# A change to a kernel

A Trainium2 kernel in raw Bass. Each change is traced through the code before it is run; then its result is given, and at the end why.

## The inputs

From the reference program:

~~~python
kernel_name = 'mk_xattn_ffn_d4_seqx_r4_d07c09'
~~~

The reference program's inputs, by name, type and shape:

~~~text
x: float32 [8, 256, 512]
ctx_1024: float32 [8, 256, 256]
fside_BxSx2_0: float32 [8, 256, 2]
mask_BxS2_bf1: bool [8, 256]
L0_xattn_Wq: float32 [512, 2048]
L0_xattn_Wk: float32 [256, 1024]
L0_xattn_Wv: float32 [256, 1024]
L0_xattn_Wo: float32 [2048, 512]
L0_ffn_router_logits: float32 [512, 8]
L0_ffn_gating_einsum: float32 [8, 2, 512, 512]
L0_ffn_linear: float32 [8, 512, 512]
L0_ffn_per_expert_scale: float32 [8]
L0_ffn_router_scale: float32 [512]
L1_xattn_Wq: float32 [512, 512]
L1_xattn_bq: float32 [512]
L1_xattn_Wk: float32 [256, 512]
L1_xattn_bk: float32 [512]
L1_xattn_Wv: float32 [256, 512]
L1_xattn_bv: float32 [512]
L1_xattn_Wkv_dca: float32 [256, 1024]
L1_xattn_bkv_dca: float32 [1024]
L1_xattn_qn_w: float32 [32]
L1_xattn_qn_b: float32 [32]
L1_xattn_kn_w: float32 [32]
L1_xattn_kn_b: float32 [32]
L1_xattn_kn_dca_w: float32 [32]
L1_xattn_kn_dca_b: float32 [32]
L1_xattn_Wo: float32 [512, 512]
L1_xattn_bo: float32 [512]
L1_ffn_W_up: float32 [2048, 512]
L1_ffn_W_gate: float32 [2048, 512]
L1_ffn_W_down: float32 [512, 2048]
L2_xattn_Wq: float32 [512, 512]
L2_xattn_Wkv: float32 [256, 1024]
L2_xattn_Wout: float32 [512, 512]
L2_xattn_bout: float32 [512]
L2_ffn_factors: float32 [8, 512, 512]
L2_ffn_bias: float32 [512]
L3_xattn_Wq: float32 [512, 2048]
L3_xattn_Wk: float32 [256, 2048]
L3_xattn_Wv: float32 [256, 2048]
L3_xattn_Wo: float32 [2048, 512]
L3_xattn_gq: float32 [128]
L3_xattn_gk: float32 [128]
L3_ffn_router_w: float32 [512, 16]
L3_ffn_router_b: float32 [16]
L3_ffn_expert_w: float32 [512, 512]
L3_ffn_expert_b: float32 [512]
~~~

## The kernel

This version passes the check below. Parts that the changes do not touch are left out, as marked.

~~~python
import concourse.bass as bass
from concourse import mybir
from concourse.alu_op_type import AluOpType as ALU
import numpy as np
ACT = mybir.ActivationFunctionType
AX = mybir.AxisListType
F32 = mybir.dt.float32
F32R = mybir.dt.float32r
BF16 = mybir.dt.bfloat16
I32 = mybir.dt.int32
U32 = mybir.dt.uint32
U8 = mybir.dt.uint8
NB, S, D, C = 8, 256, 512, 256
T = NB * S
NT = T // 128
NBLK = 39
NSIDE = 96 + 48 + 32
BASE = 16512
END = 229344
# ... lines 20 to 26 stand in the diff
    "cr": 32,
}
CHOICE = {"sorted": 33, "counts": 69, "chosen": 81}
CHOICE_ON = {"ctl": "gelu", "ctp": "hh", "cta": "down"}
CTX_ON = {"ctx2": "vd0"}
STACKS_ON = {"kw0": "moeu0", "kw1": "moeu1", "qw": "ht", "ra0": "up", "ra1": "xst", "rb0": "hh_turned", "rb1": "xs_turned", "sel": "n_hiq"}
BLOCKS = {"gelu": NBLK, "hh": NBLK, "down": NBLK}
CRANK, CBACK = (2, 5, 7), (4, 6, 8)
EXPERTS = {"raw0": 1408, "raw1": 1408, "xs0": 1664, "xs1": 1664, "n_hik": 96, "n_lok": 96, "n_ek": 39, "n_eq": 39, "x1": 304, "vd0": 16,
           "moeu0": 320, "moeu1": 304, "ht": 39, "hh_turned": 39, "up": 78, "xst": 39, "xs_turned": 39}
WIDE_0 = {"vh": 64}
NARROW_1 = {"n_qp": 16, "n_kp": 17, "n_vp": 16, "n_tq": 64, "n_tk": 64, "n_hiq": 32, "n_hik": 128, "n_loq": 32, "n_lok": 128,
            "n_eq": 103, "n_ek": 103, "n_st": 64, "n_sc": 64, "n_e": 64, "n_mx": 128, "n_pv": 32, "n_mt": 32, "n_mT": 32,
            "xs0": 1920, "xs1": 1920, "n_o": 32, "n_r": 96, "n_y": 16, "n_vv": 16, "n_xa": 16, "n_xb": 16, "n_sel": 10}
class Eng:
    def __init__(self, e):
        self.e, self.passed, self.base = e, {}, {}
# ... lines 44 to 46 left out
    def wait_ge(self, sem, value):
        if value > 0:
            value += self.base.get(sem.name, 0)
        if value > self.passed.get(sem.name, 0):
            self.passed[sem.name] = value
            self.e.wait_ge(sem, value)
# ... lines 53 to 58 left out
    def tt(self, out, a, b, op):
        return self.e.tensor_tensor(out, a, b, op)
# ... lines 61 to 98 left out
class Program:
    def __init__(self, nc, ins, out):
        self.nc, self.ins, self.out = nc, ins, out
        self.names = 0
        self.S = Sems(nc)
        for name, first in (CHOICE_ON | CTX_ON | STACKS_ON).items():
# ... lines 105 to 118 left out
        self.ones = self.sb("ones", [128, 128], F32)
# ... lines 120 to 130 left out
        self.OS = nc.dram_tensor("rows_out", (2 * T + 1, D), F32, kind="Internal").ap()
# ... lines 132 to 143 left out
    def fence(self, e, k):
        e.e.drain().then_inc(self.S["fence"], 1)
# ... lines 146 to 152 left out
        S = self.S
# ... lines 154 to 169 left out
    def pool_start(self, pool):
        S = self.S
        pool.e.memset(self.ident[:], 0.0).then_inc(S["const"], 1)
        pool.wait_ge(S["const"], 1)
        pool.e.affine_select(out=self.ident[:], in_=self.ident[:], compare_op=ALU.not_equal, fill=1.0,
                             base=0, pattern=[[-1, 128]], channel_multiplier=1).then_inc(S["const"], 1)
        pool.e.memset(self.mhalf[:], -0.5).then_inc(S["const"], 1)
    def dve_start(self, dve):
        S = self.S
        dve.e.memset(self.ones[:], 1.0).then_inc(S["dve_one"], 1)
# ... lines 180 to 184 left out
    def consts(self, e):
        e.wait_ge(self.S["const"], 3)
        e.wait_ge(self.S["dve_one"], ONE["ones"])
    def dve_stat(self, dve, n, t):
        S = self.S
# ... lines 190 to 195 left out
        S = self.S
# ... lines 197 to 199 left out
        S = self.S
# ... lines 201 to 208 left out
    def dve_ln_low(self, dve, n, t):
        S = self.S
        tok = slice(128 * t, 128 * t + 128)
        src = self.banks[t % 2][:].rearrange("p (c n) -> p c n", c=4)
        dve.wait_ge(S["xh"], ln_at(n, t))
        dve.tt(self.XL[:, :, tok], src, self.XH[:, :, tok].bitcast(F32), ALU.subtract).then_inc(S["xl"], 1)
# ... lines 215 to 225 left out
        S = self.S
# ... lines 227 to 238 left out
        S = self.S
# ... lines 240 to 249 left out
    def act_ln(self, act, n, t):
        S = self.S
# ... lines 252 to 257 left out
        src = self.banks[t % 2][:].rearrange("p (c n) -> p c n", c=4)
        act.wait_ge(S["ln_turned"], ln_at(n, t))
        act.acopy((self.XH if n in LN_SPLIT else self.XF)[:, :, tok], src).then_inc(S["xh"], 1)
# ... lines 261 to 271 left out
        S = self.S
# ... lines 273 to 275 left out
        S, x = self.S, self.late_row(n, t)
# ... lines 277 to 289 left out
    def pe_late(self, pe, n, t, U0):
        S, z, x = self.S, self.late_bank(t), self.late_row(n, t)
# ... lines 292 to 295 left out
        elif t == 9:
            if n == 7:
                pe.wait_ge(S["kl3"], 64)
            else:
                pe.wait_ge(S["k0"], 128)
# ... lines 301 to 307 left out
        S, tok = self.S, slice(128 * t, 128 * t + 128)
# ... lines 309 to 311 left out
        S, tok = self.S, slice(128 * t, 128 * t + 128)
# ... lines 313 to 455 left out
            sb("onesb", [1, 128], BF16)
            sb("mu8", [128, T], U8)
            sb("anym", [128, NB], F32)
            sb("nm", [128, NT], F32)
            sb("mrow", [128, T], BF16)
# ... lines 461 to 471 left out
            sb("gqk", [128, 1], F32)
# ... lines 473 to 485 left out
    def side_done(self, e, n):
        S, kind = self.S, self.side_load(n)[0]
        if kind == "part":
            e.wait_ge(S["n_lok"], n - 47)
# ... lines 490 to 496 left out
        S, w = self.S, self.W[0]
        kind = self.side_load(n)[0]
# ... lines 499 to 509 left out
    def act_side(self, act, n):
        S, w = self.S, self.W[0]
        kind, raw = self.side_load(n)[0], w["sraw"][:, n % 2, :]
        if kind != "factor":
            act.wait_ge(S[f"raw{n % 2}"], 16 * (n // 2 + 1))
        if kind == "part":
            act.wait_ge(S[f"xs{n % 2}"], 32 * ((n - 48) // 2))
            act.acopy(w["shi"][:, n % 2, :], raw).then_inc(S["n_hik"], 1)
        if kind == "size":
            act.act(raw, raw, ACT.Abs, accum_out=self.s48[:, n:n + 1]).then_inc(S["size"], 1)
    def pool_side(self, pool, n):
        S, w = self.S, self.W[0]
        kind, raw = self.side_load(n)[0], w["sraw"][:, n % 2, :]
        if kind == "part":
            pool.wait_ge(S["n_hik"], n - 47)
            pool.wait_ge(S[f"xs{n % 2}"], 32 * ((n - 48) // 2))
            pool.tt(w["slo"][:, n % 2, :], raw, w["shi"][:, n % 2, :].bitcast(F32), ALU.subtract).then_inc(S["n_lok"], 1)
# ... lines 527 to 541 left out
        S, w, l0 = self.S, self.W[L], L == 0
# ... lines 543 to 559 left out
        S, w = self.S, self.W[L]
# ... lines 561 to 568 left out
        S, w = self.S, self.W[L]
# ... lines 570 to 575 left out
        S, w = self.S, self.W[3]
# ... lines 577 to 580 left out
        S, w = self.S, self.W[3]
# ... lines 582 to 584 left out
        S, w, b = self.S, self.W[3], u % 8
# ... lines 586 to 588 left out
        S, w, b = self.S, self.W[3], u % 8
# ... lines 590 to 592 left out
        S, w, l0 = self.S, self.W[L], L == 0
# ... lines 594 to 596 left out
        for step, g in self.wide_steps(L):
# ... lines 598 to 621 left out
    def pool_wide(self, pool, L):
        S, w, l0 = self.S, self.W[L], L == 0
        n = 0 if l0 else 6
        for step, u in self.wide_steps(L):
# ... lines 626 to 645 left out
            if step == "scale":
                pool.wait_ge(S["dve_one"], ONE["evar"])
                self.rsqrt(pool, self.W["e"]["sm"][:, 2, :], self.W["e"]["sm"][:, 1, :]).then_inc(S["pool_one"], 1)
# ... lines 649 to 651 left out
    def pe_wide(self, pe, L):
        S, w, l0, banks = self.S, self.W[L], L == 0, self.banks
# ... lines 654 to 657 left out
        for step, u in self.wide_steps(L):
            U = U0 + u if step != "out" else U0 + u[0]
            if step == "ln":
                if u >= 4:
# ... lines 662 to 666 left out
                    elif l0:
                        pe.wait_ge(S["k0"], 2 * v + 2)
# ... lines 669 to 809 left out
    def act_wide(self, act, L):
        S, w, l0, banks = self.S, self.W[L], L == 0, self.banks
# ... lines 812 to 818 left out
        for step, u in self.wide_steps(L):
# ... lines 820 to 857 left out
            if step == "late":
# ... lines 859 to 862 left out
                act.acopy(w["KH"][:], kk, scale=w["gqk"][:, 0:1]).then_inc(S["kh"], 1)
                act.wait_ge(S["qs"], u + 1)
                act.acopy(w["QH"][:], banks[0][:].rearrange("p (h n) -> p h n", h=2)).then_inc(S["qh"], 1)
            if step == "scores":
# ... lines 867 to 876 left out
                if l0 and u < 63:
                    c = 256 * ((u + 1) % 8)
                    for qt in range(2):
                        act.wait_ge(S["exp"], 4 * U + 2 * qt + 2)
                        act.acopy(banks[2 + qt][:].rearrange("p (h n) -> p h n", h=2),
                                  w["mrow"][:, c:c + 256].unsqueeze(1).to_broadcast([128, 2, 256])).then_inc(S["seed"], 1)
# ... lines 883 to 895 left out
            if l0 and step == "proj" and u == 49:
                act.wait_ge(S["dve_one"], ONE["erl"])
                act.acopy(w["rhl"][:, :, 0:8], w["rl"][:]).then_inc(S["act_one"], 1)
    def dve_mask(self, dve):
        S, w = self.S, self.W[0]
        dve.wait_ge(S["load_a"], ONE["mask"])
        dve.red(w["anym"][:], w["mu8"][:].rearrange("p (b s) -> p b s", b=NB), ALU.max).then_inc(S["dve_one"], 1)
        dve.ts(w["mrow"][:], w["mu8"][:], 1.0, 1e30, ALU.subtract, ALU.mult).then_inc(S["dve_one"], 1)
        dve.e.memset(w["onesb"][:], 1.0).then_inc(S["dve_one"], 1)
    def dve_wide(self, dve, L):
        S, w, l0, banks = self.S, self.W[L], L == 0, self.banks
# ... lines 907 to 911 left out
        if not l0:
            dve.wait_ge(S["load_a"], ONE["gqk_in"])
            dve.tt(w["gqk"][:], w["gq"][:, 0:1], w["gq"][:, 1:2], ALU.mult).then_inc(S["dve_one"], 1)
        for step, u in self.wide_steps(L):
# ... lines 916 to 926 left out
            if step == "proj":
                j, k = u % 2, banks[1]
                if l0:
                    dve.wait_ge(S["vh"], u + 1)
                    dve.tt(w["KL"][:, 0, :], k[:, 0:256], w["KH"][:, 0, :].bitcast(F32), ALU.subtract).then_inc(S["k0"], 1)
                    v = k[:, 256:512].rearrange("p (t n) -> p t n", t=2)
                    dve.tt(w["VL"][:, j, :, :], v, w["VH"][:, j, :, :].bitcast(F32), ALU.subtract).then_inc(S["k0"], 1)
# ... lines 934 to 949 left out
                else:
                    qst = w["qst"]
                    dve.wait_ge(S["q2"], u + 1)
# ... lines 953 to 959 left out
            if step == "late":
                kk = banks[1][:].rearrange("p (h n) -> p h n", h=2)
                dve.wait_ge(S["kh"], u + 1)
                dve.stt(w["KL"][:], kk, w["gqk"][:, 0:1], w["KH"][:].bitcast(F32), ALU.mult, ALU.subtract).then_inc(S["kl3"], 1)
# ... lines 964 to 979 left out
            if step == "norm":
# ... lines 981 to 983 left out
                if l0:
                    dve.wait_ge(S["n"], self.wide_n(L, u, 1))
                    dve.ts(w["rc"][:, j, :], w["rc"][:, j, :], w["anym"][:, b:b + 1], None, ALU.mult).then_inc(S["n"], 1)
# ... lines 987 to 1065 left out
    def expert_tiles(self):
        base = self.arena
# ... lines 1068 to 1123 left out
        sb("gl", [128, 512], F32)
        sb("h", [128, 2, 512], F32)
        sb("os", [128, 2, 512], F32)
        self.W["e"] = w
    FFN1 = ["L1_ffn_W_up", "L1_ffn_W_gate", "L1_ffn_W_down"]
    def sp_experts(self, sp):
        S, w = self.S, self.W["e"]
        sp.dma(w["esc"][:], self.bcast(self.ins["L0_ffn_per_expert_scale"])).then_inc(S["load_b"], 16)
        EI = w["EI"]
        for step, j in self.block_steps():
            if step in ("wup", "wdown"):
                if j == 0:
                    sp.wait_ge(S["dve_one"], ONE["first"])
                    ex = sp.e.value_load(w["one"][0:1, 0:1], min_val=0, max_val=7)
                    bu, ch = 0, None
                else:
                    sp.wait_ge(S["dve_one"], ONE["known"])
# ... lines 1141 to 1158 left out
    def pool_experts(self, pool):
        S, w = self.S, self.W["e"]
        pool.e.iota(w["i8f"][:], [[1, 8]], base=0, channel_multiplier=0, allow_small_or_imprecise_dtypes=True)
        pool.e.iota(w["jio"][:], [[1, 40]], base=0, channel_multiplier=0, allow_small_or_imprecise_dtypes=True).then_inc(S["pool_one"], 1)
        pool.wait_ge(S["pe_one"], ONE["elt"])
        pool.e.memset(w["tri"][:], 1.0).then_inc(S["pool_one"], 1)
        pool.wait_ge(S["pool_one"], ONE["tri"] - 1)
        pool.e.affine_select(out=w["tri"][:], in_=w["tri"][:], compare_op=ALU.is_gt, fill=0.0, base=0,
                             pattern=[[1, 128]], channel_multiplier=-1).then_inc(S["pool_one"], 1)
        pool.e.iota(w["io"][:], [[1, 128]], base=0, channel_multiplier=0, allow_small_or_imprecise_dtypes=True)
        pool.e.iota(w["ic"][:], [[1, 2 * NT]], base=0, channel_multiplier=0, allow_small_or_imprecise_dtypes=True)
        pool.e.iota(w["pc"][:], [[1, 1]], base=1, channel_multiplier=1, allow_small_or_imprecise_dtypes=True).then_inc(S["pool_one"], 1)
        pool.wait_ge(S["pool_one"], ONE["places"] - 1)
        pool.copy(w["iob"][:], w["io"][:])
        pool.copy(w["jb"][:], w["jio"][:])
        pool.copy(w["icb"][:], w["ic"][:]).then_inc(S["pool_one"], 1)
        pool.wait_ge(S["dve_one"], ONE["tokens"])
        for i in range(2):
            pool.wait_ge(S[f"xs{i}"], 32 * 48 + 8 * NT)
        for step, j in self.block_steps():
# ... lines 1179 to 1182 left out
            if step == "lower":
                pool.wait_ge(S["back"], 16 * j)
                pool.wait_ge(S["os"], j + 1)
                pool.e.indirect_dma_start(self.OS, bass.IndirectOffsetOnAxis(w["row"][:, j:j + 1], 0), w["os"][:, j % 2, :],
                                          None).then_inc(S["back"], 16)
# ... lines 1188 to 1193 left out
    def pe_logits(self, pe, k, n, w, m, U0, lg):
        S, z, tok = self.S, self.banks[2 + k % 2], slice(512 * k, 512 * k + 512)
        if k == 0:
            pe.wait_ge(S["dve_one"], ONE["erlo" if n == 1 else "crl"])
# ... lines 1198 to 1205 left out
        S, w = self.S, self.W["e"]
        act.wait_ge(S["lz"], k + 1)
        act.acopy(w["lgT"][:, 512 * k:512 * k + 512], self.banks[2 + k % 2][0:16, :]).then_inc(S["lg"], 1)
    def pe_experts(self, pe):
        S, w, banks = self.S, self.W["e"], self.banks
# ... lines 1211 to 1215 left out
        z, oa = banks[2], w["OA"][:].rearrange("p t e -> p (t e)")
        pe.wait_ge(S["dve_one"], ONE["oa"])
        pe.wait_ge(S["pool_one"], ONE["tri"])
        pe.mm(z[:, 0:128], w["tri"][:], oa)
        pe.mm(z[:, 128:256], self.ones[:], oa).then_inc(S["pe_one"], 1)
        for i in range(2 * NT):
            pe.wait_ge(S["dve_one"], ONE["eoh"] + i // NT)
# ... lines 1223 to 1225 left out
        for step, j in self.block_steps():
# ... lines 1227 to 1238 left out
            if step == "upper":
                if j == 0:
                    bu = 0
                else:
                    pe.wait_ge(S["dve_one"], ONE["known"])
# ... lines 1244 to 1256 left out
            if step == "gates":
                pe.wait_ge(S["dve_one"], ONE["eow"])
# ... lines 1259 to 1268 left out
            if step == "lower":
                z = banks[6 + j % 2]
                pe.wait_ge(S["ht"], j + 1)
                pe.wait_ge(S["os"], j - 1)
# ... lines 1273 to 1284 left out
    def act_experts(self, act):
        S, w, banks = self.S, self.W["e"], self.banks
        sm = w["sm"]
        act.wait_ge(S["dve_one"], ONE["edl"])
        act.act(sm[:, 4, :], sm[:, 3, :], ACT.Exp).then_inc(S["act_one"], 1)
        for step, j in self.block_steps():
# ... lines 1291 to 1294 left out
            if step == "upper":
                act.wait_ge(S["up"], 2 * j + 1)
                act.wait_ge(S["hh"], j)
                act.act(w["gl"][:], banks[2][:], ACT.Gelu_apprx_tanh).then_inc(S["gelu"], 1)
# ... lines 1299 to 1305 left out
        S, sm = self.S, self.W["e"]["sm"]
# ... lines 1307 to 1312 left out
    def dve_experts(self, dve):
        S, w, banks = self.S, self.W["e"], self.banks
# ... lines 1315 to 1321 left out
        dve.wait_ge(S["pool_one"], ONE["ers"])
# ... lines 1323 to 1334 left out
        dve.wait_ge(S["pool_one"], ONE["iota"])
# ... lines 1336 to 1393 left out
        dve.wait_ge(S["pool_one"], ONE["places"])
# ... lines 1395 to 1397 left out
        dve.wait_ge(S["dve_one"], ONE["eplace"])
# ... lines 1399 to 1465 left out
        for step, j in self.block_steps():
# ... lines 1467 to 1470 left out
            if step == "upper":
# ... lines 1472 to 1474 left out
                dve.tt(w["h"][:, j % 2, :], banks[3][:], w["gl"][:], ALU.mult).then_inc(S["hh"], 1)
# ... lines 1476 to 1479 left out
            if step == "lower":
                dve.wait_ge(S["down"], j + 1)
                dve.wait_ge(S["back"], 16 * (j - 1))
                dve.ts(w["os"][:, j % 2, :], banks[6 + j % 2][:], w["gate"][:, j:j + 1], None, ALU.mult).then_inc(S["os"], 1)
# ... lines 1484 to 1501 left out
    def bcast(self, src):
        n = int(np.prod(src.shape))
        return src.rearrange("(a n) -> a n", a=1).to_broadcast([128, n])
    PLACES = {
        1: {"st": (-4, 1, 5.5, 9), "s": (-11, -9.5, -7.5, -3.5), "pv": (6, 16), "div": (10, 18), "mt": (-8.5, 0),
            "k0": (-32.5, -24), "k1": (-32.5, -24), "q0": (-28, -19), "q1": (-27.5, -19), "q2": (-23, -14),
            "k2": (-21, -19.5), "q3": (-20.5, -12), "k3": (-16.5, -9), "kp": -72.5, "kb": -72, "ksq": -67.5, "kst": -67,
            "ksc": -60.5, "qp": (-67, -65.5), "qb": -63.5, "qsq": -61.5, "qst": -59, "qsc": -52, "vp": -21.5, "vb": -21,
            "out": (48.5, 51.5), "add": 54, "make": 30, "stat": 95.5, "gl": -116.5, "ga": -94, "gn": -82.5, "gt": -74,
            "rows1": (-0.5, 4.5, 7, 7, 3.5), "q1st": (0.5, 0, 9, 7, 4), "qsc1": (-3, 6, 8, 4, 1.5),
            "k1st": (17, -1.5, 11.5, 8, 4), "low1": (-7.5, -7.5), "lowq1": (-20, -4)},
        2: {"ps": (1, 3, 5, 7, 9, 11, 13, 15), "st": (0, 2, 4, 6, 8, 10, 12, 14),
            "s": (-12, -10, -8, -6, -4, -2, 0, 2), "pv": (5, 9, 13, 17), "div": (11, 18.5), "mt": (-5, 3),
            "kp": -69, "krd": -68.5, "krp": -66, "qp": (-65, -65), "qrd": -64.5, "qrp": -62,
            "kt": -57, "kl": -56, "kw": -51.5, "qt": -49, "ql": -48, "qw": -43.5, "rk": (-18, -15), "rq": (-17.5, -14.5),
# ... lines 1517 to 1522 stand in the diff
            places.setdefault(place, []).append((kind, a))
        def first(kind, n):
            for shift, kinds in (("rows1", "gl ga gn gt"), ("q1st", "qp qb qsq qst qrd qrp"), ("qsc1", "qsc"),
                                 ("k1st", "kp kb ksq kst ksc krd krp"), ("low1", "k0 k1 k2 k3"), ("lowq1", "q0 q1 q2 q3"),
                                 ("kt1", "kt kl kw"), ("qt1", "qt ql qw")):
                if kind in kinds.split() and n < len(at.get(shift, ())):
                    return at[shift][n]
            return 0
        for p in range(2 * NB):
            base = 16 * p
            for kind in ("st", "s", "pv", "div") if L == 1 else ("st", "ps", "s", "pv", "div"):
                for u, place in enumerate(at[kind]):
                    put(base + place, kind, len(at[kind]) * p + u)
            for i in range(2):
                put(base + at["mt"][i], "mt", (p, i))
                for kind in ("rk", "rq") if L == 2 else ():
                    put(base + at[kind][i], kind, (p, i))
                for kind in ("k0", "k1", "k2", "k3", "q0", "q1", "q2", "q3") if L == 1 else ():
                    put(base + at[kind][i] + first(kind, 2 * p + i), kind, (p // 2 * 2 + i, p % 2))
        for t in range(NT):
            for i in range(2):
                if L == 1 or t > 1:
                    put(16 * t + at["qp"][i] + first("qp", t), "qp", (t, i))
                put(16 * t + at["out"][i], "out", (t, i))
            for kind in (("gl", "ga", "gn", "gt", "kp", "kb", "ksq", "kst", "ksc", "qb", "qsq", "qst", "qsc", "vp", "vb", "add", "stat") if L == 1 else
                         ("kp", "krd", "krp", "qrd", "qrp", "vp", "vb", "add", "stat", "kt", "kl", "kw", "qt", "ql", "qw")):
                if not (t < 2 and kind in (("kp", "kb", "ksq", "kst", "ksc") if L == 1 else self.EARLY)):
                    put(16 * t + at[kind] + first(kind, t), kind, t)
        order = ("mix make gl ga gn gt st ps s pv out kp qp vp add kb qb vb krd qrd div krp qrp ksq qsq kst qst ksc qsc "
                 "mt k2 q2 k3 q3 k0 q0 k1 q1 kt qt kl ql kw qw rk rq stat").split()
        if L == 2:
            put(16 * 15, "mix", 0)
        else:
            put(16 * 15 + at["make"], "make", 0)
# ... lines 1557 to 1563 stand in the diff
        w["before6"], w["before7"], w["rope"], w["stack"], w["turn"] = {}, {}, {}, {}, {}
        last6 = last7 = None
        if L == 2:
            w["rope"] = {("k", 0): 0, ("k", 1): 1, ("q", 0): 2, ("q", 1): 3}
        for chain in (("kb", "kst", "ksc"), ("qb", "qst", "qsc")) if L == 1 else ():
            done = [kind[-2:] for kind, a in w["steps"] if kind in chain]
            assert done == ["kb", "st", "sc"] * (len(done) // 3) or done == ["qb", "st", "sc"] * (len(done) // 3)
        for kind, a in w["steps"]:
            if kind in ("qp", "out"):
# ... lines 1573 to 1575 left out
            if kind in ("kp", "qp", "vp", "out") and not self.early_query(L, kind, a):
# ... lines 1577 to 1588 left out
    def narrow_tiles(self, L):
        l1 = L == 1
        H, HD = (16, 32) if l1 else (32, 16)
# ... lines 1592 to 1629 left out
            sb("om", [128, 16], F32)
# ... lines 1631 to 1683 left out
    def pe_key(self, pe, kind, t, z):
        S, w = self.S, self.W[1]
        if kind == "size":
            pe.wait_ge(S["tscale"], 1)
            pe.mm(z[:, 0:3], self.ones[:], self.W["t"]["s3"][:, 0, :]).then_inc(S["pe_one"], 1)
# ... lines 1689 to 1699 left out
    def wait_key(self, e, kind, t):
        if kind == "size":
            e.wait_ge(self.S["tscale"], 2)
        elif kind == "dv":
            e.wait_ge(self.S["dve_one"], ONE["vdd"])
        else:
            e.wait_ge(self.S["dk1"], 4 * self.k_no(1, kind, t) + 1)
    def dve_key_out(self, dve, kind, t, z):
        S, w = self.S, self.W[1]
# ... lines 1709 to 1726 left out
        if kind == "k":
            keys = w["bkv"][:].rearrange("p (h e d) -> p h e d", e=2, d=32)
            dve.wait_ge(S["cen1"], 59)
            if t >= 4:
                dve.wait_ge(S["n_lok"], w["stack"]["k", (t - 4, 1)] + 1)
# ... lines 1732 to 1743 left out
        S, ki = self.S, self.k_no(1, kind, t)
# ... lines 1745 to 1748 left out
        S, st, ki = self.S, self.W[1]["st"], self.k_no(1, kind, t)
# ... lines 1750 to 1754 left out
        S, st, ki = self.S, self.W[1]["st"], self.k_no(1, kind, t)
# ... lines 1756 to 1758 left out
        S, st, ki = self.S, self.W[1]["st"], self.k_no(1, kind, t)
# ... lines 1760 to 1763 left out
        S, w, ki = self.S, self.W[1], self.k_no(1, kind, t)
# ... lines 1765 to 1772 left out
    def sp_dca(self, sp, i):
        S, w = self.S, self.W[1]
# ... lines 1775 to 1781 left out
        if i == 1:
            sp.wait_ge(S["dve_one"], ONE["vdd"])
# ... lines 1784 to 1807 left out
        S, w = self.S, self.W[2]
# ... lines 1809 to 1812 left out
        S, w = self.S, self.W[2]
# ... lines 1814 to 1819 left out
        S = self.S
# ... lines 1821 to 1828 left out
        S, w = self.S, self.W[2]
# ... lines 1830 to 1843 left out
        S, w = self.S, self.W[2]
# ... lines 1845 to 1861 left out
        S, b, i = self.S, t // 2, t % 2
# ... lines 1863 to 1868 left out
        S, w = self.S, self.W[2]
# ... lines 1870 to 1877 left out
    def stack_views(self, L, kind, t, hh):
        w = self.W[L]
        d = w["HD"]
        if kind == "q":
            src = self.queries(L, t)[:, 2 * hh:2 * hh + 2, :].rearrange("p c (h d) -> p c h d", d=d)
            v = w["stq"][:].rearrange("p (c h s d) -> p c h s d", c=2, s=4, d=d)
            return src, [v[:, :, :, s, :] for s in range(4)]
        src = w["cb"][t % 4][:, 256 * hh:256 * hh + 256].rearrange("p (h d) -> p h d", d=d)
        v = w["stk"][:, t % 2, :].rearrange("p (h s d) -> p h s d", s=4, d=d)
        return src, [v[:, :, s, :] for s in (0, 2, 1, 3)]
# ... lines 1888 to 1890 left out
        S, (kind, t) = self.S, use
# ... lines 1892 to 1895 left out
        if kind in ("kp", "qp") and L == 2:
# ... lines 1897 to 1904 left out
        S, (kind, a) = self.S, use
# ... lines 1906 to 1915 left out
    def wait_rows(self, e, L, kind, t):
        S = self.S
        if L == 2:
            e.wait_ge(S["rp2"], self.W[L]["rope"][kind, t] + 1)
        elif kind == "q":
            e.wait_ge(S["pq1"], 3 * t + 3)
        else:
            e.wait_ge(S["pk1"], 3 * self.k_no(L, kind, t) + 3)
            if t % 2:
                e.wait_ge(S[f"os{t // 2 % 2}"], 16 * (t // 4 + 1))
# ... lines 1926 to 1937 left out
    def sp_narrow_early(self, sp):
        S, w = self.S, self.W[1]
        sp.wait_ge(S["os"], 12)
# ... lines 1941 to 1947 left out
        S, w, l1 = self.S, self.W[L], L == 1
# ... lines 1949 to 1960 left out
    def sp_narrow(self, sp, L):
        S, w, l1 = self.S, self.W[L], L == 1
        back = self.OS[1:2 * T + 1, :].rearrange("(k t p) d -> t p k d", k=2, p=128)
        if not l1:
# ... lines 1965 to 1967 left out
            for first in (48, 112):
                sp.dma(keys[first:first + 4], sel.to_broadcast([4, 4, 1024])).then_inc(S["sel"], 16)
        for step, a in w["steps"]:
            if step == "gl":
                sp.wait_ge(S["gsum"], 3 * (a - 2) + 1)
                sp.dma(w["gt"][:, a % 2, :, :], back[a]).then_inc(S[f"x{2 + a % 2}"], 16)
                if a == 1:
                    self.sp_narrow_load(sp, 1)
            if step == "mt":
                p, k = a
                sp.wait_ge(S["n_mT"], 2 * p + k + 1)
                src = w["mT"][:, k, :].bitcast(F32)
                dst = w["qT"][:, p % 2, 4 * k:4 * k + 4, :].bitcast(F32)
                if l1:
                    sp.dma(dst[96:104], src.unsqueeze(1).to_broadcast([8, 4, 256])).then_inc(S[f"xs{k}"], 16)
                else:
                    sp.dma(dst[48:52], src[0:4].unsqueeze(1).to_broadcast([4, 4, 256])).then_inc(S[f"xs{k}"], 16)
                    sp.dma(dst[112:116], src[4:8].unsqueeze(1).to_broadcast([4, 4, 256])).then_inc(S[f"xs{k}"], 16)
            if step in ("kw", "qw"):
                self.sp_parts(sp, step[0], a)
            if step in ("rk", "rq"):
                self.sp_stacks(sp, step[1], *a)
            if step == "mix":
# ... lines 1991 to 1997 stand in the diff
                self.sp_make_early(sp)
            if step == "ksc" and a % 2:
                b = a // 2
                sp.wait_ge(S["pk1"], 3 * (a + 1) + 3)
                sp.dma(w["cb"][a % 4][112:128, :], self.DC[16 * b:16 * b + 16, 0:512]).then_inc(S[f"os{b % 2}"], 16)
    def sp_make_early(self, sp):
        S, w = self.S, self.W["t"]
# ... lines 2005 to 2008 left out
    def pool_ones(self, pool, x, first, c):
        S = self.S
        for a in range(2):
# ... lines 2012 to 2014 left out
            n = int(np.prod(x.shape[3:-1]))
            pool.e.affine_select(out=x[:, a], in_=x[:, a], compare_op=ALU.not_equal, fill=1.0, base=-first,
                                 pattern=[[-1, 4], [0, n], [1, d]] if n > 1 else [[-1, 4], [1, d]], channel_multiplier=0
# ... lines 2018 to 2023 stand in the diff
    def pool_narrow(self, pool, L):
        S, w, l1 = self.S, self.W[L], L == 1
        k = 16 if l1 else 32
        part = lambda x: x.bitcast(F32).rearrange("p (h s d) -> p h s d", s=4, d=w["HD"])[:, :, 3, :]
        if l1:
            pool.e.memset(part(w["stq"][:]), 0.0)
            x = [part(w["stk"][:, i, :]) for i in range(2)]
# ... lines 2031 to 2033 left out
            pool.e.affine_select(out=x[1], in_=x[0], compare_op=ALU.is_ge, fill=0.0, base=111, pattern=[[0, 8], [0, 32]],
                                 channel_multiplier=-1)
            pool.e.affine_select(out=w["tmp"][:], in_=w["tmp"][:], compare_op=ALU.is_ge, fill=0.0, base=-112, pattern=[[0, 8], [0, 32]],
                                 channel_multiplier=1).then_inc(S["n_sel"], 1)
# ... lines 2038 to 2043 stand in the diff
            pool.wait_ge(S["n_sel"], 1)
            pool.e.affine_select(out=sel, in_=sel, compare_op=ALU.not_equal, fill=1.0, base=0,
# ... lines 2046 to 2079 stand in the diff
            if step == "qst":
                pool.wait_ge(S["dq1"], 4 * t + 3)
                self.rsqrt(pool, w["st"][:, 1, :], w["st"][:, 0, :]).then_inc(S["pq1"], 1)
            if step == "qsc" and t >= 2:
# ... lines 2084 to 2113 left out
    def pe_narrow(self, pe, L):
        S, w, l1, banks = self.S, self.W[L], L == 1, self.banks
# ... lines 2116 to 2120 left out
        for step, t in w["steps"]:
# ... lines 2122 to 2136 left out
            if step == "qp":
# ... lines 2138 to 2142 left out
                if i == 0:
                    self.wait_projected(pe, L, ("qp", t - 1) if self.early_query(L, step, t) else w["before6"][step, t])
# ... lines 2145 to 2161 left out
            if step in ("k2", "k3", "q2", "q3"):
                q, i = step[0] == "q", step[1] == "3"
                m = w["stack"][step[0], t]
                pe.wait_ge(S["pool_one"], ONE["ready1" if l1 else "ready2"])
                pe.wait_ge(S["n_loq" if q else "n_lok"], m + 1)
# ... lines 2167 to 2198 left out
            if step == "pv":
# ... lines 2200 to 2204 left out
                pe.wait_ge(S["pool_one"], ONE["ready1" if l1 else "ready2"])
# ... lines 2206 to 2242 left out
        S, w = self.S, self.W[2]
# ... lines 2244 to 2246 left out
    def act_narrow(self, act, L):
        S, w, l1, banks = self.S, self.W[L], L == 1, self.banks
        U, SC = w["U"], w["SC"]
        z7 = banks[7][:].rearrange("p (c n) -> p c n", c=4)
        for step, t in w["steps"]:
            if step == "ln":
                self.act_ln(act, 4, t)
            if step == "gt":
                if t >= 8:
                    act.wait_ge(S["n_loq"], max(w["stack"]["q", (t - 8, hh)] for hh in range(2)) + 1)
# ... lines 2257 to 2268 left out
            if step == "vb" and not l1:
                b = t // 2
                act.wait_ge(S["n_vp"], t + 1)
                act.wait_ge(S["pool_one"], ONE["ready2"])
                act.wait_ge(S["n_pv"], U * (b - 1))
                for e in range(2):
                    vv = w["V"][:, b % 2, t % 2, :].rearrange("p (h e d) -> p h e d", e=2, d=32)[:, :, e, 16 * e:16 * e + 16]
# ... lines 2276 to 2282 left out
            if step in ("k0", "q0"):
                kind, (tile, hh) = step[0], t
                m = w["stack"][kind, t]
# ... lines 2286 to 2292 stand in the diff
                kind, (tile, hh), i = step[0], t, int(step[1]) - 2
                p = tile // 2 * 2 + hh
                act.wait_ge(S["n_t" + kind], w["turn"][step, t] + 1)
# ... lines 2296 to 2311 left out
    def sq_before(self, L, step, t):
        kinds = ("ksq",) if step == "qsq" else ("qsq",)
        steps = self.W[L]["steps"]
# ... lines 2315 to 2317 left out
        S, w = self.S, self.W[1]
# ... lines 2319 to 2339 left out
        S, w = self.S, self.W[2]
# ... lines 2341 to 2364 left out
    def dve_narrow(self, dve, L):
        S, w, l1, banks = self.S, self.W[L], L == 1, self.banks
        U = w["U"]
        z6 = banks[6][:]
        if l1:
# ... lines 2370 to 2380 stand in the diff
                dve.e.bn_stats(self.st[:, t, :], x).then_inc(S["gsum"], 1)
                dve.wait_ge(S["gsum"], 3 * t + 2)
                dve.e.bn_aggr(self.mv[:, t, :], self.st[:, t, :]).then_inc(S["gsum"], 1)
                dve.wait_ge(S["gsum"], 3 * t + 3)
# ... lines 2385 to 2424 left out
                dve.tt(parts[:, 1], banks[7][:].rearrange("p (c n) -> p c n", c=4), parts[:, 0].bitcast(F32), ALU.subtract
                       ).then_inc(S["n_lo" + kind], 1)
            if step == "vb" and l1:
# ... lines 2428 to 2434 stand in the diff
                p, u = t // U, t % U
                k, v = u // (U // 2), u % (U // 2)
                z = self.psum[:, 2:4, :].rearrange("p a (q n) -> p a q n", q=2)
# ... lines 2438 to 2522 left out
        S, w = self.S, self.W["t"]
# ... lines 2524 to 2538 left out
        S, w = self.S, self.W["t"]
        for step, r in self.ternary_steps():
# ... lines 2541 to 2545 left out
        S, w = self.S, self.W["t"]
        for step, u in self.ternary_steps():
# ... lines 2548 to 2563 left out
        S, w, banks = self.S, self.W["t"], self.banks
        for step, u in self.ternary_steps():
# ... lines 2566 to 2605 left out
        S, w, banks = self.S, self.W["t"], self.banks
        scale = w["s3"][:, 1, :]
        for step, u in self.ternary_steps():
# ... lines 2609 to 2627 left out
        S, w, banks = self.S, self.W["t"], self.banks
# ... lines 2629 to 2631 left out
        for step, u in self.ternary_steps():
# ... lines 2633 to 2689 left out
        S = self.S
# ... lines 2691 to 2693 left out
        S, w = self.S, self.W["m"]
# ... lines 2695 to 2698 left out
    def pool_mix_early(self, pool):
        S, w = self.S, self.W["m"]
        pool.wait_ge(S["act_one"], ONE["mfh"])
        pool.tt(w["fl"][:], w["acc"][:], w["fh"][:].bitcast(F32), ALU.subtract).then_inc(S["pool_one"], 1)
    def sp_mix(self, sp):
        S, w = self.S, self.W["m"]
# ... lines 2705 to 2710 left out
        S, w = self.S, self.W["m"]
        for step, t in self.mix_steps():
# ... lines 2713 to 2724 left out
    def pe_mix(self, pe):
        S, w, banks = self.S, self.W["m"], self.banks
        for step, t in self.mix_steps():
# ... lines 2728 to 2733 left out
            if step == "mix":
                z = banks[2 + t % 4]
                tok = slice(128 * t, 128 * t + 128)
                pe.wait_ge(S["pool_one"], ONE["mfl"])
# ... lines 2738 to 2745 left out
        for step, t in self.mix_steps():
# ... lines 2747 to 2757 left out
        S, w, banks = self.S, self.W["m"], self.banks
        for step, t in self.mix_steps():
# ... lines 2760 to 2833 left out
        S, w = self.S, self.W["c"]
# ... lines 2835 to 2841 left out
        S, w = self.S, self.W["c"]
# ... lines 2843 to 2849 left out
        S, w = self.S, self.W["c"]
# ... lines 2851 to 2858 left out
        S, w = self.S, self.W["c"]
# ... lines 2860 to 2862 left out
        S, w = self.S, self.W["c"]
# ... lines 2864 to 2869 left out
    def pool_choice(self, pool):
        S, w = self.S, self.W["c"]
# ... lines 2872 to 2875 left out
        pool.e.affine_select(out=w["J"][:], in_=w["J"][:], compare_op=ALU.not_equal, fill=1.0, base=-127,
                             pattern=[[1, 128]], channel_multiplier=1).then_inc(S["ctl"], 1)
        pool.wait_ge(S["ctl"], 2)
        for i, n in enumerate((32, 16)):
            pool.e.affine_select(out=w["sg"][:, i:i + 1], in_=w["sg"][:, i:i + 1], compare_op=ALU.is_gt, fill=-1.0, base=n,
                                 pattern=[[0, 1]], channel_multiplier=-1).then_inc(S["ctl"], 1)
# ... lines 2882 to 2885 left out
        pool.e.affine_select(out=w["TRI"][:], in_=w["ALL"][:], compare_op=ALU.is_gt, fill=0.0, base=0,
                             pattern=[[1, 128]], channel_multiplier=-1).then_inc(S["ctl"], 1)
# ... lines 2888 to 2891 left out
    def pe_choice(self, pe):
        S, w, banks = self.S, self.W["c"], self.banks
# ... lines 2894 to 2898 left out
        L = (w["L0"], w["L1"])
        for step, k in self.choice_steps():
            if step == "y":
                t, c = k
                z, tok = banks[4 + t % 2], slice(128 * t, 128 * t + 128)
                if c == 0:
                    pe.wait_ge(S["dve_one"], ONE["cwl"] + 1)
# ... lines 2906 to 2911 left out
            if step == "table":
                pe.wait_ge(S["dve_one"], ONE["cprob"])
# ... lines 2914 to 2939 left out
        S, w, banks = self.S, self.W["c"], self.banks
        act.wait_ge(S["cmax"], 3)
        act.act(w["LG"][:], w["LG"][:], ACT.Exp).then_inc(S["act_one"], 1)
        for step, k in self.choice_steps():
# ... lines 2944 to 2962 left out
    def dve_choice(self, dve):
        S, w, banks = self.S, self.W["c"], self.banks
# ... lines 2965 to 3000 left out
        for k in range(3):
            m = 64 >> k
            first = banks[6][:, 0:m]
# ... lines 3004 to 3016 left out
            for i, d in enumerate((64, 32, 16, 8, 4, 2, 1)):
                x = (w["A"], w["L1" if k == 0 else "L0"])
                src, dst = x[i % 2], x[1 - i % 2]
# ... lines 3020 to 3023 left out
        tv, gt, eq, rk, cn, q, lim = (w[x] for x in ("tv", "gt", "eq", "rk", "cn", "q", "lim"))
# ... lines 3025 to 3056 left out
        dve.wait_ge(S["dve_one"], ONE["ccc"])
# ... lines 3058 to 3155 left out
        sp, S = Eng(e), self.S
# ... lines 3157 to 3196 left out
    for L, kw in ((0, 128), (3, 256)):
# ... lines 3198 to 3235 left out
~~~

## The check

Each version is built for the chip and then run in the instruction-level simulator with its race detector on. The run must end, and the outputs must be finite and agree with the reference within bounds. A version can fail by a data race, a semaphore race, a deadlock, NaN or inf, wrong values, a read of memory that it has not written, or a refusal by the build. The simulator fills memory that was never written with NaN and refuses most reads of bytes that still belong to an earlier tile. The race detector takes semaphore waits and drains, with what follows from them, as order. Queue order serves between TensorE's matmuls and transposes, except in the row-tile case below; on another engine it does not order a compute instruction's write after an earlier compute instruction's read, whatever the distance. It also counts as data races, when nothing orders them, two engines on one PSUM bank and 32-partition quadrant, reads included; two matmuls from different row tiles of one tiling mode into one bank and quadrant; and two Pool instructions in which different Q7 cores both read or both write the same 16 partitions, the cores being counted from each operand's start partition. A wait on an engine's compute instruction covers its earlier compute instructions. Most reads of SBUF or PSUM bytes last written under another tensor's name are refused, padding included.

## Change 1, to the kernel above

~~~diff
--- before.py
+++ after.py
@@ -20,7 +20,7 @@
 ONE = {
     "erh": 1, "eexp": 2, "cos": 3, "sin": 4, "mfh": 5, "crh": 6, "cwh": 7, "cexp": 9,
     "elt": 1, "ecount": 2, "etab": 3, "ewt": 4, "vdp": 5, "tsum": 6, "clt": 7, "cgate": 8,
-    "ones": 1, "anym": 2, "mrow": 3, "onesb": 4, "erl": 5, "erlo": 6, "evar": 7, "oa": 8, "edl": 9, "first": 10, "eplace": 11, "eob": 12, "eoh": 13, "tokens": 15, "known": 16, "eow": 17, "vdd": 18, "gqk": 19, "crl": 20, "cwl": 21, "cprob": 23, "ccc": 24,
+    "ones": 1, "anym": 2, "mrow": 3, "onesb": 4, "erl": 5, "erlo": 6, "evar": 7, "oa": 8, "edl": 9, "first": 10, "eplace": 11, "eob": 12, "eoh": 13, "tokens": 15, "known": 16, "eow": 17, "vdd": 18, "vzero": 19, "gqk": 20, "crl": 21, "cwl": 22, "cprob": 24, "ccc": 25,
     "ers": 1, "iota": 2, "tri": 4, "places": 6, "ready1": 7, "ready2": 8, "mfl": 9,
     "mask": 16, "rl_in": 48, "n_wd": 64, "n_pos": 80, "gqk_in": 128, "cw": 144,
     "esc": 16, "n_cd": 32, "macc": 48, "cb": 64,
@@ -1517,6 +1517,10 @@
             "vp": -29, "vb": -28, "out": (39, 39), "add": 40, "stat": 49,
             "kt1": (-5, -18), "qt1": (-11.5, -24.5)}}
     EARLY = ("kp", "krd", "krp", "qp", "qrd", "qrp")
+    OPENING = """gl0 gl1 vp0 vb0 k0(0,0) k1(0,0) k0(1,0) k1(1,0) vp1 vb1 kp2 kb2 k2(0,0) k2(1,0) k3(0,0) k3(1,0)
+                 ga0 gn0 gt0 ga1 qp(0,0) qp(0,1) gn1 gl2 qb0 qsq0 k0(0,1) k1(0,1) qst0 gt1 qp(1,0) qp(1,1) ga2 k2(0,1)
+                 qsc0 qb1 qsq1 q0(0,0) q1(0,0) qst1 q2(0,0) q3(0,0) k3(0,1) k0(1,1) k1(1,1) gl3 gn2 gt2 qsc1 k2(1,1)
+                 q0(1,0) q1(1,0) k3(1,1) q2(1,0) q3(1,0)"""
     def narrow_list(self, L):
         at, places = self.PLACES[L], {}
         def put(place, kind, a):
@@ -1557,7 +1561,11 @@
         steps = [] if L == 1 else [("ln", NT - 1)]
         for place in sorted(places):
             steps += sorted(places[place], key=lambda x: order.index(x[0]))
-        return steps
+        if L == 2:
+            return steps
+        named = {f"{kind}{a}".replace(" ", ""): (kind, a) for kind, a in steps}
+        opening = [named[x] for x in self.OPENING.split()]
+        return opening + [x for x in steps if x not in opening]
     def narrow_before(self, L):
         w = self.W[L]
         w["steps"] = self.narrow_list(L)
@@ -1991,7 +1999,7 @@
                 self.sp_mix_early(sp)
             if step == "vb" and l1 and a % 2:
                 b = a // 2
-                sp.wait_ge(S["pool_one"], ONE["ready1"])
+                sp.wait_ge(S["dve_one"], ONE["vzero"])
                 sp.wait_ge(S["n_pv"], 4 * (b - 1))
                 sp.dma(w["V"][112:128, b % 2, 2, :], self.DC[16 * b:16 * b + 16, 512:1024]).then_inc(S[f"vd{b % 2}"], 16)
             if step == "make":
@@ -2018,6 +2026,7 @@
                                  ).then_inc(S["n_sel"], 1)
             c += 2
         return c
+    K_FIRST = (("k1", (0, 0)), ("k1", (1, 0)))
     def pool_leave_experts(self, pool):
         pool.e.memset(self.W[1]["om"][:], 1.0).then_inc(self.S["fence"], 1)
         pool.wait_ge(self.S["fence"], 10)
@@ -2038,6 +2047,13 @@
             pool.wait_ge(S["n_sel"], c + 1)
             pool.tt(x[1], x[1], w["tmp"][:], ALU.add).then_inc(S["n_sel"], 1)
             c += 2
+            pool.wait_ge(S["back"], 16 * NBLK)
+            pool.e.affine_select(out=w["os"][:, 0:16], in_=w["om"][:], compare_op=ALU.is_ge, fill=0.0, base=111,
+                                 pattern=[[0, 16]], channel_multiplier=-1)
+            pool.e.affine_select(out=w["os"][:, 16:32], in_=w["om"][:], compare_op=ALU.is_ge, fill=0.0, base=-112,
+                                 pattern=[[0, 16]], channel_multiplier=1)
+            pool.e.memset(w["o1"][:, 0:16], 1.0)
+            pool.e.memset(w["o1"][:, 16:32], 0.0)
         else:
             sel = w["sel"]
             pool.e.memset(sel, 0.0).then_inc(S["n_sel"], 1)
@@ -2046,34 +2062,29 @@
                                  pattern=[[-1, 4], [0, 256]], channel_multiplier=1).then_inc(S["n_sel"], 1)
             c = 2
         pool.wait_ge(S["n_sel"], c)
-        if not l1:
+        if l1:
+            pool.e.drain().then_inc(S["pool_one"], 1)
+        else:
             for e in range(2):
                 pool.e.memset(w["oe"][:, e, 16 * e:16 * e + 16], 1.0)
                 pool.e.memset(w["oe"][:, e, 16 - 16 * e:32 - 16 * e], 0.0)
             pool.e.memset(w["V"][:], 0.0).then_inc(S["pool_one"], 1)
         for step, t in w["steps"]:
-            if step == "gl":
+            if step == "gl" and t >= 2:
                 x = self.X[:, t, :]
                 pool.wait_ge(S[f"x{2 + t % 2}"], 16 * (t // 2 + 2))
                 pool.tt(x, x, w["gt"][:, t % 2, 0, :], ALU.add).then_inc(S["gadd"], 1)
             if step == "ga":
                 pool.wait_ge(S["var"], ln_var(2, t))
                 self.rsqrt(pool, self.rs[:, t:t + 1], self.sc1[:, t:t + 1]).then_inc(S["rs"], 1)
-                if t == 0:
-                    pool.e.affine_select(out=w["os"][:, 0:16], in_=w["om"][:], compare_op=ALU.is_ge, fill=0.0, base=111,
-                                         pattern=[[0, 16]], channel_multiplier=-1)
-                    pool.e.affine_select(out=w["os"][:, 16:32], in_=w["om"][:], compare_op=ALU.is_ge, fill=0.0, base=-112,
-                                         pattern=[[0, 16]], channel_multiplier=1)
-                    pool.e.memset(w["o1"][:, 0:16], 1.0)
-                    pool.e.memset(w["o1"][:, 16:32], 0.0)
-                    pool.e.memset(w["V"][:, :, 1, :], 0.0)
-                    pool.e.memset(w["V"][:, :, 2, :], 0.0).then_inc(S["pool_one"], 1)
             if step == "add" and l1 and t == NT - 3:
                 pool.e.drain()
-            if step in ("k1", "q1"):
+            if step in ("k1", "q1") and (step, t) not in self.K_FIRST:
                 kind, (tile, hh) = step[0], t
                 m = w["stack"][kind, t]
                 src, part = self.stack_views(L, kind, tile, hh)
+                if kind == "k" and m == len(self.K_FIRST):
+                    pool.wait_ge(S["n_lok"], m)
                 self.wait_rows(pool, L, kind, tile)
                 pool.wait_ge(S["n_hiq" if kind == "q" else "n_hik"], m + 1)
                 pool.tt(part[2], src, part[0].bitcast(F32), ALU.subtract).then_inc(S["n_loq" if kind == "q" else "n_lok"], 1)
@@ -2286,7 +2297,6 @@
                 src, part = self.stack_views(L, kind, tile, hh)
                 self.wait_rows(act, L, kind, tile)
                 self.wait_stacked(act, L, kind, m)
-                act.wait_ge(S["pool_one"], ONE["ready1" if l1 else "ready2"])
                 act.acopy(part[0], src)
                 act.acopy(part[1], src).then_inc(S["n_hiq" if kind == "q" else "n_hik"], 1)
             if step in ("k2", "k3", "q2", "q3"):
@@ -2370,11 +2380,21 @@
             st = w["st"]
             cols = lambda v: v.rearrange("p (h d) -> p h d", d=32)
             keys = w["bkv"][:].rearrange("p (h e d) -> p h e d", e=2, d=32)
+            dve.e.memset(w["V"][:, :, 1:3, :], 0.0).then_inc(S["dve_one"], 1)
         for step, t in w["steps"]:
+            if (step, t) in self.K_FIRST and l1:
+                m = w["stack"]["k", t]
+                src, part = self.stack_views(L, "k", *t)
+                self.wait_rows(dve, L, "k", t[0])
+                dve.wait_ge(S["n_hik"], m + 1)
+                dve.tt(part[2], src, part[0].bitcast(F32), ALU.subtract).then_inc(S["n_lok"], 1)
             if step == "make":
                 self.dve_make(dve, 0)
             if step == "ga":
                 x = self.X[:, t, :]
+                if t < 2:
+                    dve.wait_ge(S[f"x{2 + t % 2}"], 32)
+                    dve.tt(x, x, w["gt"][:, t % 2, 0, :], ALU.add).then_inc(S["gadd"], 1)
                 dve.wait_ge(S["gadd"], t + 1)
                 dve.tt(x, x, w["gt"][:, t % 2, 1, :], ALU.add).then_inc(S["gsum"], 1)
                 dve.wait_ge(S["gsum"], 3 * t + 1)
@@ -2428,7 +2448,7 @@
                 b, i = t // 2, t % 2
                 rows = slice(0, 112 if i else 128)
                 dve.wait_ge(S["n_vp"], t + 1)
-                dve.wait_ge(S["pool_one"], ONE["ready1"])
+                dve.wait_ge(S["dve_one"], ONE["vzero"])
                 dve.wait_ge(S["n_pv"], 4 * (b - 1))
                 dve.tt(cols(w["V"][rows, b % 2, i, :]), cols(banks[6][rows, :]), keys[rows, :, 1, :], ALU.add).then_inc(S["n_vv"], 1)
             if step == "s":
~~~

### Trace

1. Inventory of the diff.
- `ONE`: `vzero` 19 is inserted; `gqk`, `crl`, `cwl`, `cprob`, `ccc` rise by one.
- `OPENING` and `narrow_list`: a new head of the L=1 step list.
- SP `vb`: the wait on `ready1` becomes a wait on `vzero`.
- `K_FIRST`: names k1 (0,0) and k1 (1,0).
- `pool_narrow`: `os`/`o1` fills move to the start behind `back`, a drain posts `pool_one`, the V memsets go, the gl adds for t<2 go, two k1 steps are skipped, and an `n_lok` wait is added.
- `act_narrow`: the `ready1` wait goes from k0/q0.
- `dve_narrow`: V memset with `dve_one`, two k1 subtractions, two gl adds; `vb` waits on `vzero`.

2. Counts of `dve_one`. The new memset is the only added increment, placed when layer 1's narrow part starts. `gqk` is posted in `dve_wide` for L=3, later, so 20 fits, and `crl` 21, `cwl` 22, `cprob` 24, `ccc` 25 shift alike. Is `vdd` (18) already posted? No step kind of `PLACES` makes it, so it belongs to an earlier part; its posting line is left out.

3. Count of `pool_one`. `places` is 6. One increment was removed (last V memset at ga 0) and one added (the drain), so `ready1` stays 7. In L=2 the V memset still posts 8.

4. Do all opening names exist? `f"{kind}{a}"` without blanks gives `gl0`, `k0(0,0)`, `qp(0,1)`. Kinds kp and kb start at t=2, and only `kp2 kb2` are named. k0(t,h) comes from `(p // 2 * 2 + i, p % 2)`: p=0 gives (0,0),(1,0); p=1 gives (0,1),(1,1). All are present.

5. The chain assertion. q chain: qb0 qst0 qsc0 qb1 qst1 qsc1, right. k chain: kb2 in the opening; then places kst2 = 32-67+11.5 = -23.5, ksc2 = -17, kb3 = 48-72+8 = -16. The triple stays whole.

6. Dependencies in the opening. gt0 precedes qp(0,·), gt1 precedes qp(1,·), qsc0 precedes q0(0,0), qsc1 precedes q0(1,0), and gl2 precedes ga2. vp/vb take context rows whose kp for tiles 0 and 1 already ran early. SP's load of layer 1 follows gl1 as before, when ga0 (-94.5) also came after gl1 (-96), so that load cannot rest on a gated row. Step gl3 makes SP wait for `gsum` 4, posted by ga1, which precedes it. No cycle appears.

7. Bank order. Between gn1 and gt1 the list has gl2 qb0 qsq0 k0 k1 qst0, none of which turns a stack into bank 7; gn2 and gt2 are adjacent. For bank 6, each of vp0/vb0, vp1/vb1, kp2/kb2, qp(0,·)/qb0 and qp(1,·)/qb1 closes before the next opens. `before6` and `before7` are computed from the new list; their bodies are left out.

8. Can `gadd` be met by the wrong increment? DVE posts 1 and 2, Pool posts 3 at gl2. If Pool's came before DVE's second, `dve.wait_ge(S["gadd"], 2)` could pass early. SP's wait before the gl2 load is only `gsum` 1, from ga0, so the DMA alone does not order it. Pool's own list, however, has ga1 before gl2, and ga1 does `pool.wait_ge(S["var"], ln_var(2, t))` with t=1. That variance follows tile 1's `bn_aggr`, which follows DVE's `gadd` 2. The place of gl2 after ga1 closes it.

9. Buffer `gt`. Both reads of slot 0 are on DVE now; the first add is waited on through `gadd`, the second posts `gsum` 1, and SP waits for that before gl2 overwrites. DVE's wait of 32 on x2/x3 equals Pool's former 16*(t//2+2) for t=0,1.

10. `n_lok` from two engines. In list order the k stacks are (0,0)=0, (1,0)=1, (0,1)=2, (1,1)=3. DVE posts 1 and 2, each behind `n_hik` m+1. Pool at m=2 has `pool.wait_ge(S["n_lok"], m)`, so its third increment follows both. That also orders the overwrite of part[2] in slot 0. In L=2 no k1 steps exist, so neither branch fires.

11. Stack slots. `stk[:, t % 2]`: k3(0,0) and k3(1,0) come before k0(0,1), and k3(0,1) before k0(1,1); ACT has `wait_stacked`. `stq` has one slot: q2, q3 of (0,0) come before q0(1,0).

12. Does ACT need the removed `ready1`? ACT writes parts 0 and 1 (s=0 and 2 for keys), DVE part 2; Pool's ones are s=3. The bytes are disjoint. Could expert scatters still read under the stacks? In the passing version Pool memsets part 3 of `stq` and the `stk` views at the start, ahead of the gated rows, and s=3 is interleaved with the others through the whole tile. The stacks therefore were already written there without a `back` wait on that path. PE still waits `ready1` before k2, k3, q2, q3, so the ones are seen.

13. Pool's `os`/`o1`. They used to come after ga0, behind the returned rows. Now `pool.wait_ge(S["back"], 16 * NBLK)` stands in: 39 scatters at 16 each, all issued earlier on Pool. `om` was written before the fence wait of 10. The drain then covers these fills before `ready1`; the four unposted fills write disjoint columns.

14. V. The memset covers indices 1 and 2 of both buffers, exactly the two removed ones. `vb` of tile 1 writes `V[0:112, 0, 1]` after `vzero`; SP writes `V[112:128, 0, 2]` after `vzero`. PE's reads in pv were behind `n_vv`, a DVE increment that covers the earlier memset. Question: what lay under V before? The DVE memset has no `back` wait, whereas Pool's memset had one through gl0's rows. If V overlapped the experts' `os` or `row`, the last scatter would race. Both tile addresses are left out, so no overlap is shown.

15. SP's read of DC for b=0 comes earlier. DC's writes are in `sp_dca`, in part left out; the early key tile 1 already needs DC's other columns. No printed line shows the new place outrunning them.

16. New DVE operands: float32 SBUF subtraction and addition over matching partitions, and an SBUF memset. All are legal.

17. Weighing. The dangerous shared counters `gadd` and `n_lok` are closed by ga1's `var` wait and the added `n_lok` wait. The riskiest new access is the early V memset: its users are closed by `vzero`, but its older DMA readers depend on an unseen address. The printed lines show no fault, so the forecast is a pass, with a data race as the alternative.

Verdict before the run: it passes the check (chance of passing: 71 in 100).

### Result

The version passed the check. It also gave the right result on a Trainium2 chip.

## Why change 1 passed

A near version failed with a data race:

~~~text
RaceCondition: Single-core race (core 0)
WRITE(nos_121_169) without proper synchronization with prior op READ(erow_56_104) that updates s_back to 624, but this WRITE only waited on s_back >= 608.
Prior Instruction I-46597 :  PL DMACopy out=[dt.float32@rows_out_set:[[512, 4097], [1, 512]]] in=[dt.float32@eos_99_147_set:[[1024, 128], [1, 512]], dt.int32@erow_56_104_set+38:[[40, 128], [1, 1]], R[Pool_last_index_46595]] queue=qPoolDynamic mode=Copy oob_is_err=True cce_op=AluOpType.bypass single_packet=False ant_dge_precooked=False  update:S[s_back]+=16
[cut]
~~~

From that version to this one:

~~~diff
--- before.py
+++ after.py
@@ -2048,4 +2048,5 @@
             pool.tt(x[1], x[1], w["tmp"][:], ALU.add).then_inc(S["n_sel"], 1)
             c += 2
+            pool.wait_ge(S["back"], 16 * NBLK)
             pool.e.affine_select(out=w["os"][:, 0:16], in_=w["om"][:], compare_op=ALU.is_ge, fill=0.0, base=111,
                                  pattern=[[0, 16]], channel_multiplier=-1)
~~~

The delicate spot is the fill of layer 1's `w["os"]`, now moved to the start of `pool_narrow`. It reuses bytes of the experts' `row` tile, as the near version's message shows: WRITE(nos_121_169) against READ(erow_56_104). The reader is the last scatter, I-46597, with column offset 38. That is block j = 38, the last of the 39 counted from 0, and its completion takes `back` to 16 * 39 = 624.

Before issuing it, Pool had only run `pool.wait_ge(S["back"], 16 * j)`, which is 608 for j = 38. Issuing a DMA from Pool's queue does not show that it has finished reading. The near version differs by one line, and the message reports exactly "only waited on s_back >= 608". `pool.wait_ge(S["back"], 16 * NBLK)` waits for 624 ahead of the fills, so the scatter is finished.

The deciding rule is that a DMA is complete only at its full semaphore count. The DMA page of the Trainium skill states it, and the message applies it to this write after read. In the kernel before the change the fills followed `ga` 0: its `var` wait stood behind the gated rows read back from `OS`. SP's own wait before that read-back is left out.

The trace in hindsight. The forecast was right. Step 13 decided the tested place: it names the added `back` wait as the stand-in for the returned rows and counts 39 scatters at 16 each. It does not say that `os` lies over `row`; the message shows that. Step 17 ranked the V memset as riskiest instead. Step 2 on where `vdd` is posted, step 7 on `before6` and `before7`, step 14 on V's address and on `n_vv` before pv, and step 15 on the early read of `DC` rested on left-out lines or a guess. The pass settles them for the simulator's check; the chip run shows only a right result.

To carry over. When a fill of a reused tile is moved ahead of the steps that indirectly waited for an old DMA, check that the engine waits for the full count of the last DMA reading those bytes. The wait made before issuing that DMA covers only its predecessors.
